# A change to a kernel

A Trainium2 kernel in raw Bass. Each change is traced through the code before it is run; then its result is given, and at the end why.

## The inputs

From the reference program:

~~~python
kernel_name = 'mk_lm_tower_d1_tok_ids2048_r4_105da2'
~~~

The reference program's inputs, by name, type and shape:

~~~text
x: int32 [16, 512]
L0_tok_emb_table: float32 [50257, 128]
L0_tok_conv_w: float32 [128, 128, 3]
L0_tok_conv_b: float32 [128]
L0_tok_spos0: float32 [128, 128]
L0_tok_spos1: float32 [128, 128]
L0_attn_Wq: float32 [512, 512]
L0_attn_bq: float32 [512]
L0_attn_Wk: float32 [512, 512]
L0_attn_bk: float32 [512]
L0_attn_Wv: float32 [512, 512]
L0_attn_bv: float32 [512]
L0_attn_Wout: float32 [512, 512]
L0_attn_bout: float32 [512]
L0_ffn_ln_gamma: float32 [512]
L0_ffn_ln_beta: float32 [512]
L0_ffn_spline_bases: float32 [64, 8, 16]
L0_ffn_spline_slopes: float32 [64, 8, 16]
L0_ffn_output_scale: float32 [64]
~~~

## The kernel

This version passes the check below. Parts that the changes do not touch are left out, as marked.

~~~python
from contextlib import ExitStack
import numpy as np
import concourse.bass as bass
from concourse import mybir
F32 = mybir.dt.float32
F32R = mybir.dt.float32r
BF16 = mybir.dt.bfloat16
I32 = mybir.dt.int32
ALU = mybir.AluOpType
ACT = mybir.ActivationFunctionType
X_AXIS = mybir.AxisListType.X
P = 128
B = 16
T = 512
C = 128
R = 4
H, DH = 16, 32
G = 4
HG = H // G
KT = T // P
SLOTS = G * KT
NT = 64
DS = 8
CL = 8
GRID = 16
LN_EPS = 1e-5
BIG = 1e30
SCORE_ROWS = 3 * DH
SHIFT_ROWS = SCORE_ROWS + 2
UNITS = [
# ... lines 31 to 47 left out
ORDER = [u for slot in UNITS for u in slot]
BANK = {name: k % 2 for k, (name, _) in enumerate(ORDER)}
PARTS = {"Q": KT, "K": KT, "V": KT, "O": KT, "C": 3}
MAX_STEPS = [[(1, s) for s in range(3, 6)], [(1, s) for s in range(6, 11)], [(1, s) for s in range(11, 16)],
             [(2, s) for s in range(0, 3)]]
LN2_SLOT = [2, 4]
NORM_SLOT = [4, 6, 9, 11]
SIGN_SLOT = [5, 7, 10, 12]
ROUTE_SLOT = [7, 9, 11, 14]
PICK_SLOT = [8, 10, 13, 15]
RELOAD_SLOT = 13
IDS_SLOT = 0
GATHER_SLOT = 3
EMBED_SLOT = 5
SEL_NORM_SLOT = [10, 13]
STATS_SLOT = [15, 1]
LN1_SLOT = 2
Z_SLOT = [3, 4]
SEL_EXP_SLOT = [9, 12]
# ... lines 67 to 69 left out
def order_of_slots():
    slots = []
    for t in range(SLOTS):
        parts = [("U", name, off, p) for name, off in UNITS[t] for p in range(PARTS.get(name[0], 1))]
        maxima = [("M", *m) for m in MAX_STEPS[t % KT]]
        rest = interleave(maxima[1:], parts)
        few = 1 if len(rest) < 8 else 2
        steps = [("S", 0), maxima[0], ("S", 1)] + rest[:2] + [("S", 2)] + rest[2:2 + few] + [("S", 3)] + rest[2 + few:]
        slots.append((steps, [("PV",), ("SUM",)]))
    ordered = []
    for steps, end in slots:
        outs = {}
        for k, (kind, *unit) in enumerate(steps):
            if kind == "U" and unit[2] == PARTS.get(unit[0][0], 1) - 1:
                at = min(k + 2, len(steps))
                for ahead in range(k + 1, at):
                    if steps[ahead][0] == "U" and BANK[steps[ahead][1]] == BANK[unit[0]]:
                        at = ahead
                        break
                outs.setdefault(at, []).append(("E", unit[0], unit[1]))
        ordered.append([s for k in range(len(steps) + 1) for s in outs.get(k, []) + steps[k:k + 1]] + end)
    return ordered
SLOT_STEPS = order_of_slots()
FRONT_LOADS = 6
CONST_LOADS = 14
AHEAD = 4
FRONT_STEPS = 5
LN1_STEPS = 8
LN2_STEPS = 19
CHOOSE_STEPS = 9
ROUTE_STEPS = 17
def run_batches(eng, batch):
    for b in range(-2, 2):
        batch(b)
    with eng.Fori(2, B - 2) as b:
        batch(b)
    for b in range(B - 2, B + 1):
        batch(b)
def preparing(b, t, slot):
    return isinstance(b, int) and b == -1 and t == slot
def present(n):
    return not isinstance(n, int) or 0 <= n < B
def wait(eng, sem, value):
    if isinstance(value, int) and value <= 0:
        return
    eng.wait_ge(sem, value)
def apart(eng, carrier):
    eng.sem_inc(carrier, 1)
def build(nc, io):
    with ExitStack() as ctx:
        def sb(name, shape, dt=F32):
            return ctx.enter_context(nc.sbuf_tensor(name, shape, dt))
        def ps(name, shape):
            return ctx.enter_context(nc.psum_tensor(name, shape, F32))
        def sem(name):
            return ctx.enter_context(nc.semaphore(name))
        q_stack = sb("q_stack", [P, G, HG, T], F32R)
        k_stack = sb("k_stack", [P, G, HG, T], F32R)
        wq = [sb(f"wq_{p}", [P, KT, T], F32R) for p in ("hi", "lo")]
        wk = [sb(f"wk_{p}", [P, KT, T], F32R) for p in ("hi", "lo")]
        wv = [sb(f"wv_{p}", [P, KT, T], F32R) for p in ("hi", "lo")]
# ... lines 131 to 133 left out
        prob = sb("prob", [P, HG, T])
        attn_t = sb("attn_t", [P, KT, T])
        back_h = sb("back_h", [P, R, T])
        h_emb = sb("h_emb", [P, 2 + T])
        h_rest = sb("h_rest", [P, R - 1, T])
# ... lines 139 to 144 left out
        xf = sb("xf", [P, 2, T])
        sign = sb("sign", [P, 2, T], BF16)
        gamma = sb("gamma", [P, T])
# ... lines 148 to 154 left out
        ident = sb("ident", [P, P])
# ... lines 156 to 183 left out
        tile_max = sb("tile_max", [P, NT])
        tile_min = sb("tile_min", [P, NT])
        iota_tile = sb("iota_tile", [P, NT])
# ... lines 187 to 189 left out
        row_base = sb("row_base", [P, B, R])
        tile_idx = sb("tile_idx", [P, B, R])
        slices = sb("slices", [P, B, R, DS])
        table = sb("table", [NT, 2 * DS * GRID + 3])
        mean_slope = sb("mean_slope", [NT, DS])
        tile_sign = sb("tile_sign", [NT, DS])
        def onehots(n):
            return xf[:, n % 2, 0:R * NT].rearrange("p (r t) -> p r t", t=NT)
        def onehot_t4(n):
            return (prob, v, attn_t, back_h)[n // 4][0:NT, n % 4, :]
        def onehot_t(n, r):
            return onehot_t4(n)[:, r * P:(r + 1) * P]
        def by_token(buf):
            return buf.rearrange("p a b -> p (a b)").rearrange("p (k j) -> p k j", j=DS)
        def grids(buf):
            return buf.rearrange("p (r j g) -> p r j g", r=R, j=DS)
        tok = gamma[:, 0:3 * B * R].rearrange("p (c k) -> p c k", c=3)
        span = gamma[:, 3 * B * R:4 * B * R]
        place = beta[:, 0:B * R].bitcast(I32).rearrange("p (b r) -> p b r", r=R)
        grid_val = gamma[:, 4 * B * R:4 * B * R + R * DS].rearrange("p (r j) -> p r j", j=DS)
        cell, above, cell_int = by_token(sel[:, :, :]), by_token(emb[:, :, :]), by_token(posenc[:, :, :].bitcast(I32))
        delta = sel_t[:, :].rearrange("p (b r j) -> p b r j", b=B, r=R)
        def work(n):
            return grids(h_rest[:, n % 2, :])
        def mask(n):
            return grids(recip[:, :] if n % 2 else h_rest[:, 2, :])
        ps_t = ps("ps_t", [P, 2, T])
        ps_m = ps("ps_m", [P, 2, T])
        ps_u = ps("ps_u", [P, 2, T])
        ps_v = ps("ps_v", [P, T])
        ps_s = ps("ps_s", [P, T])
# ... lines 221 to 258 left out
        max_ready = sem("max_ready")
# ... lines 260 to 264 left out
        prob_ready = sem("prob_ready")
        attn_mm = sem("attn_mm")
        raw_ready = sem("raw_ready")
# ... lines 268 to 279 left out
        base_out = sem("base_out")
# ... lines 281 to 284 left out
        dve_carrier = sem("dve_carrier")
        pool_carrier = sem("pool_carrier")
        sync_carrier = sem("sync_carrier")
        fin_vec = sem("fin_vec")
        fin_pe = sem("fin_pe")
        fin_tok = sem("fin_tok")
        fin_tab = sem("fin_tab")
        fin_act = sem("fin_act")
        fin_delta = sem("fin_delta")
        fin_free = sem("fin_free")
        scattered = sem("scattered")
        freed = {"EX": (h_emb_ready, 1, 1), "SEL0T": (sel_t_ready, 2, 1), "CONV": (conv_ready, 1, 1),
                 "EXT0": (ext_ready, 2, 1), "XCT": (sel_exp, 2, 2), "SEL1T": (sel_t_ready, 2, 2),
# ... lines 298 to 305 left out
        def wait_bank(pe, b, name):
            at = [u for u, _ in ORDER].index(name)
            for back in range(1, 3 * len(ORDER)):
# ... lines 309 to 311 left out
                if BANK[before] == BANK[name] and present(b + turn + offset):
                    s, per, within = freed[before]
                    wait(pe, s, (b + turn + offset) * per + within)
                    return
        def unit_bank(name):
            return ps_u[:, BANK[name], :]
        def h_tile(r):
            return h_emb[:, 2:2 + T] if r == 0 else h_rest[:, r - 1, :]
        def next_group(b, g, ahead=1):
            return (b, g + ahead) if g + ahead < G else (b + 1, g + ahead - G)
        def group_before(b, g):
            return (b, g - 1) if g > 0 else (b - 1, G - 1)
# ... lines 324 to 337 left out
                     (iota_tile[:, :], io["iota_tile"].partition_broadcast(P)),
# ... lines 339 to 355 left out
            def prepare():
                sp.wait_ge(setup_vec, 5)
                sp.dma_start(recip[0:1, :].rearrange("o (t j) -> o t j", j=DS), tile_sign[:, :]).then_inc(sign_row, 16)
# ... lines 359 to 381 left out
            def batch(b):
                for t in range(SLOTS):
                    if preparing(b, t, 0):
                        prepare()
                    for kind, name, offset in [s for s in SLOT_STEPS[t] if s[0] == "E"]:
                        n = b + offset
                        if not present(n):
                            continue
                        if name == "EX":
                            sp.wait_ge(h_emb_ready, n + 1)
                            spill(n, 0)
                        elif name in ("EXT0", "EXT1"):
                            which = int(name[-1])
                            sp.wait_ge(ext_ready, 2 * n + which + 1)
                            spill(n, 2 * which + 1)
                        elif name == "CONV":
                            sp.wait_ge(conv_ready, n + 1)
                            spill(n, 2)
                        elif name[0] in "QK":
                            to_stack(n, int(name[1]), "QK".index(name[0]))
                        elif name[:2] == "MT":
                            shift_rows(n, int(name[2]))
                    if t in NORM_SLOT and present(b - 1):
                        n, r = b - 1, NORM_SLOT.index(t)
                        sp.wait_ge(base_ready, n * R + r + 1)
                        apart(sp, sync_carrier)
                        sp.dma_start(out_rows[n, r], back_h[:, r, :]).then_inc(base_out, 16)
                    first = isinstance(b, int) and b == -2
                    if t == IDS_SLOT and present(b + 2) and not first:
                        sp.wait_ge(rows_in, 64 * (b + 2))
                        apart(sp, sync_carrier)
                        sp.dma_start(token_ids[:, :], x_ids[b + 2]).then_inc(ids_in, 16)
                    if t == RELOAD_SLOT and present(b):
                        sp.wait_ge(spilled, 64 * (b + 1))
                        apart(sp, sync_carrier)
                        wait(sp, base_out, 64 * b)
                        apart(sp, sync_carrier)
                        for r in range(R):
                            sp.dma_start(back_h[:, r, :], out_rows[b, r]).then_inc(back_in, 16)
# ... lines 421 to 425 left out
        def _(pe):
# ... lines 427 to 487 left out
            def batch(b):
                for t in range(SLOTS):
                    g, kt = divmod(t, KT)
                    if preparing(b, t, 5):
                        prepare()
                    for step in SLOT_STEPS[t]:
                        mn, mg = next_group(b, g, step[1]) if step[0] == "M" else (B, 0)
                        if present(mn):
                            s = step[2]
                            i, qt = divmod(s, KT)
                            if s == 0:
                                pe.wait_ge(q_stack_in, 80 * (G * mn + mg + 1))
                                pe.wait_ge(k_stack_in, 80 * (G * mn + mg + 1))
                            wait(pe, max_ready, 64 * mn + 16 * mg + s - 1)
                            mm(ps_m[:, s % 2, :], q_stack[0:SCORE_ROWS, mg, i, qt * P:(qt + 1) * P],
                               k_stack[0:SCORE_ROWS, mg, i, :], start=True, stop=True).then_inc(max_mm, 1)
                        elif step[0] == "S" and present(b):
                            i = step[1]
                            if kt == 0 and i == 0:
                                pe.wait_ge(shift_in, 32 * (G * b + g + 1))
                            wait(pe, prob_ready, 64 * b + 4 * t + i - 1)
                            mm(ps_t[:, i % 2, :], k_stack[0:SHIFT_ROWS, g, i, kt * P:(kt + 1) * P],
                               q_stack[0:SHIFT_ROWS, g, i, :], start=True, stop=True).then_inc(score_mm, 1)
                        elif step[0] == "U" and present(b + step[2]):
                            unit(b, step[1], b + step[2], step[3])
                        elif step[0] == "PV" and present(b):
                            if g == 0:
                                pe.wait_ge(v_ready, KT * b + kt + 1)
                            if kt == 0:
                                wait(pe, raw_ready, G * b + g)
                            for i in range(HG):
                                hh = HG * g + i
                                pe.wait_ge(prob_ready, 64 * b + 4 * t + i + 1)
                                mm(ps_v[DH * i:DH * (i + 1), :], v[:, kt, DH * hh:DH * (hh + 1)], prob[:, i, :],
                                   start=(kt == 0), stop=(kt == KT - 1))
                        elif step[0] == "SUM" and present(b):
                            for i in range(HG):
                                last = mm(ps_s[DH * i:DH * (i + 1), :], ones[:, 0:DH], prob[:, i, :],
                                          start=(kt == 0), stop=(kt == KT - 1))
                            last.then_inc(attn_mm, 1)
            def prepare():
                pe.wait_ge(sign_row, 16)
                pe.wait_ge(setup_vec, 2)
                mm(unit_bank("EX"), ones[0:1, :], recip[0:1, :], start=True, stop=True).then_inc(sign_bcast, 1)
                pe.wait_ge(setup_vec, 6)
                pe.wait_ge(weight_in, 16 * 4)
                pe.wait_ge(setup_vec, 7)
                for c in range(KT):
                    last = mm(unit_bank("EX"), sel[:, c, :], wo[:, c, :], start=(c == 0), stop=(c == KT - 1))
                last.then_inc(bias_mm, 1)
                pe.wait_ge(setup_vec, 8)
                pe.wait_ge(weight_lo, 3)
            pe.wait_ge(setup_vec, 2)
            pe.wait_ge(front_in, 16 * FRONT_LOADS)
            run_batches(pe, batch)
            pe.wait_ge(route_vec, ROUTE_STEPS * R * B)
            nc.tensor.transpose(ps_m[0:NT, 0, 0:P], tile_max[:, :], ident[:, :])
            nc.tensor.transpose(ps_m[0:NT, 1, 0:P], tile_min[:, :], ident[:, :]).then_inc(fin_pe, 1)
            for n in range(B):
                pe.wait_ge(fin_vec, 1 + n)
                if n >= 2:
                    pe.wait_ge(fin_act, n - 1)
                for r in range(R):
                    last = nc.tensor.transpose(ps_u[0:NT, n % 2, r * P:(r + 1) * P], onehots(n)[:, r, :], ident[:, :])
                last.then_inc(fin_pe, 1)
            pe.wait_ge(fin_vec, 1 + B)
            def rows_of(n):
                pe.wait_ge(fin_act, n + 1)
                for r in range(R):
                    k = 3 * (n * R + r)
                    bank = (ps_s, ps_v)[n // AHEAD % 2]
                    last = mm(bank[:, k:k + 3], onehot_t(n, r), table[:, 256:259], start=True, stop=True)
                return last
            for n in range(AHEAD):
                last = rows_of(n)
            last.then_inc(fin_tok, 1)
            for n in range(B):
                pair = (ps_t, ps_m)[n % 2]
                if n >= 2:
                    pe.wait_ge(fin_free, n - 1)
                for r in range(R):
                    last = mm(pair[:, r // 2, (r % 2) * 256:(r % 2) * 256 + 256], onehot_t(n, r), table[:, 0:256],
                              start=True, stop=True)
                last.then_inc(fin_tab, 1)
                if n + AHEAD < B:
                    last = rows_of(n + AHEAD)
                    if n % AHEAD == AHEAD - 1:
                        last.then_inc(fin_tok, 1)
        @block.scalar
        def _(act):
            a = nc.scalar.activation
            def prepare():
                act.wait_ge(weight_in, 16 * 4)
                for src, dst in ((prob, wq), (v, wk), (attn_t, wv)):
                    a(dst[0][:, :, :], src[:, :, :], ACT.Copy).then_inc(weight_hi, 1)
                act.wait_ge(const_in, 16 * CONST_LOADS)
            def z_tiles(n, half):
                act.wait_ge(ln1_pool, LN1_STEPS * (n + 1))
                act.wait_ge(spilled, 64 * (n + 1))
                for r in range(2 * half, 2 * half + 2):
                    a(h_tile(r), h_tile(r), ACT.Identity, bias=shift1[:, r:r + 1],
                      scale=rstd1[:, r:r + 1]).then_inc(z_ready, 1)
            def sel_exps(n, which, src):
                act.wait_ge(sel_max, 2 * n + which + 1)
                wait(act, front_mm, 7 * n + (2 if which else -1))
                for t in range(KT):
                    last = a(sel[:, t, :], src[:, t, :], ACT.Exp, bias=sel_stat[:, 1, t:t + 1],
# ... lines 595 to 638 left out
            def raw(n, g):
                if not present(n):
                    return
                act.wait_ge(attn_mm, 16 * n + 4 * g + 4)
                wait(act, attn_ready, G * n + g)
                a(recip[:, :], ps_s[:, :], ACT.Copy)
                wait(act, out_mm, R * n)
                a(attn_t[:, g, :], ps_v[:, :], ACT.Copy).then_inc(raw_ready, 1)
            def stages(b, t):
# ... lines 648 to 664 left out
                if present(n) and t in SIGN_SLOT:
                    r = SIGN_SLOT.index(t)
                    act.wait_ge(xf_ready, R * n + r + 1)
                    wait(act, route_vec, ROUTE_STEPS * (R * n + r - 2) + 1)
                    a(sign[:, r % 2, :], xf[:, r % 2, :], ACT.Sign).then_inc(sign_ready, 1)
            def batch(b):
                for t in range(SLOTS):
                    if preparing(b, t, 0):
                        prepare()
                    for step in SLOT_STEPS[t]:
                        if step[0] == "S" and present(b):
                            i = step[1]
                            act.wait_ge(score_mm, 64 * b + 4 * t + i + 1)
                            if i == 0:
                                wait(act, attn_mm, 16 * b + t)
                            a(prob[:, i, :], ps_t[:, i % 2, :], ACT.Exp, scale=float(DH) ** -0.5).then_inc(prob_ready, 1)
                        if step == ("S", 3):
                            stages(b, t)
                        if step == ("S", 1) and t % KT == 0:
                            raw(*group_before(b, t // KT))
                        elif step[0] == "E" and present(b + step[2]):
                            unit(b, step[1], b + step[2])
            act.wait_ge(front_in, 16 * FRONT_LOADS)
            run_batches(act, batch)
            act.wait_ge(base_out, 64 * B)
            for n in range(B):
                act.wait_ge(fin_pe, 2 + n)
                a(onehot_t4(n), ps_u[0:NT, n % 2, :], ACT.Copy).then_inc(fin_act, 1)
        @block.vector
        def _(dve):
            vec = nc.vector
            vec.memset(k_stack[SCORE_ROWS:P, :, :, :].bitcast(F32), 1.0).then_inc(setup_vec, 1)
            vec.memset(ones[:, :], 1.0)
            vec.memset(h_emb[:, 0:2], 0.0)
            vec.memset(expo[:, :], -0.5)
            vec.memset(tile_max[:, :], -BIG)
            vec.memset(tile_min[:, :], BIG).then_inc(setup_vec, 1)
            def prepare():
                dve.wait_ge(const_in, 16 * CONST_LOADS)
                vec.reduce_sum(mean_slope[:, :], table[:, 128:256].rearrange("t (j g) -> t j g", g=GRID), X_AXIS).then_inc(setup_vec, 1)
                dve.wait_ge(setup_vec, 3)
                vec.tensor_scalar(tile_sign[:, :], mean_slope[:, :], 0.0, None, ALU.is_lt).then_inc(setup_vec, 1)
                dve.wait_ge(setup_vec, 4)
                vec.scalar_tensor_tensor(tile_sign[:, :], mean_slope[:, :], 0.0, tile_sign[:, :],
                                         ALU.is_gt, ALU.subtract).then_inc(setup_vec, 1)
                dve.wait_ge(sign_bcast, 1)
                vec.tensor_copy(slope_sign[:, :], unit_bank("EX")).then_inc(setup_vec, 1)
                for c in range(KT):
                    last = vec.tensor_scalar(sel[:, c, :], ones[:, :], bv[:, c:c + 1], None, ALU.mult)
                last.then_inc(setup_vec, 1)
                dve.wait_ge(bias_mm, 1)
                vec.tensor_tensor(bout[:, :], unit_bank("EX"), bout[:, :], ALU.add).then_inc(setup_vec, 1)
                for k, (src, dst) in enumerate(((prob, wq), (v, wk), (attn_t, wv))):
                    dve.wait_ge(weight_hi, k + 1)
                    vec.tensor_tensor(dst[1][:, :, :], src[:, :, :], dst[0][:, :, :].bitcast(F32), ALU.subtract).then_inc(weight_lo, 1)
                dve.wait_ge(weight_lo, 3)
            def embed(n):
                dve.wait_ge(rows_in, 64 * (n + 1))
                vec.scalar_tensor_tensor(emb[:, :, :], emb[:, :, :], float(np.sqrt(np.float32(C))), posenc[:, :, :],
                                         ALU.mult, ALU.add).then_inc(emb_ready, 1)
# ... lines 725 to 736 left out
            def unit(b, name, n):
                bank = unit_bank(name)
                j = int(name[-1]) if name[-1].isdigit() else 0
                if name == "EX":
                    dve.wait_ge(emb_ready, n + 1)
                    selection_max(n, 0, emb[:, :, :])
                elif name == "XCT":
                    dve.wait_ge(front_mm, 7 * n + 4)
                    selection_max(n, 1, bank.rearrange("p (t c) -> p t c", t=KT))
                elif name[:2] == "ZT":
                    dve.wait_ge(z_hi, KT * n + j + 1)
                    vec.tensor_tensor(z_t[1][:, j, :], bank, z_t[0][:, j, :].bitcast(F32), ALU.subtract).then_inc(z_lo, 1)
                elif name[0] in "QK":
                    which = "QK".index(name[0])
                    dve.wait_ge(qk_hi_ready, 8 * n + 2 * j + which + 1)
                    vec.scalar_tensor_tensor(qk_part[1][:, which, :], bank, bqk[:, which, j:j + 1],
                                             qk_part[0][:, which, :].bitcast(F32), ALU.add, ALU.subtract).then_inc(qk_lo_ready, 1)
                elif name[:3] == "OUT":
                    dve.wait_ge(out_mm, R * n + j + 1)
                    dve.wait_ge(bout_added, R * n + R)
                    vec.tensor_tensor(back_h[:, j, :], bank, back_h[:, j, :], ALU.add).then_inc(h2_ready, 1)
                    dve.wait_ge(h2_ready, R * n + j + 1)
                    vec.bn_stats(stats2[:, j, :], back_h[:, j, :]).then_inc(ln2_stats, 1)
                    dve.wait_ge(ln2_stats, 2 * (R * n + j) + 1)
                    wait(dve, ln2_pool, LN2_STEPS * (2 * (n - 1) + j // 2 + 1))
                    apart(dve, dve_carrier)
                    vec.bn_aggr(mv2[:, j, :], stats2[:, j, :]).then_inc(ln2_stats, 1)
# ... lines 764 to 780 left out
                def step(ins):
                    done[0] += 1
                    ins.then_inc(route_vec, 1)
                    return first + done[0]
# ... lines 785 to 806 left out
                def step(ins):
                    done[0] += 1
                    ins.then_inc(route_vec, 1)
                    return first + done[0]
# ... lines 811 to 824 left out
            def routing(b, t):
                for slot, stage in ((PICK_SLOT, pick), (ROUTE_SLOT, route)):
                    if t in slot and present(b - 1):
                        for count in stage(b - 1, slot.index(t)):
                            yield
                            dve.wait_ge(route_vec, count)
            def batch(b):
                for t in range(SLOTS):
                    g, kt = divmod(t, KT)
                    mn, mg = next_group(b, g)
                    an, ag = group_before(b, g)
                    group = G * mn + mg
                    if t in SEL_NORM_SLOT and present(b + 2):
                        selection_norm(b + 2, SEL_NORM_SLOT.index(t))
                    if kt == KT - 1 and present(mn):
                        dve.wait_ge(max_ready, 16 * group + 16)
                        wait(dve, shift_mm, group)
                        vec.tensor_scalar(shift[:, 0:16], row_max[:, mg % 2, :], -1.0, None, ALU.mult).then_inc(shift_ready, 1)
                        dve.wait_ge(shift_ready, 2 * group + 1)
                        vec.scalar_tensor_tensor(shift[:, 16:32], row_max[:, mg % 2, :], -1.0, shift[:, 0:16].bitcast(F32),
                                                 ALU.mult, ALU.subtract).then_inc(shift_ready, 1)
                    between = routing(b, t)
                    if kt == 0:
                        normed = 0
                    norm_goal = 0 if not present(an) else HG if kt > 0 or ag == G - 1 else HG // 2
                    for step in SLOT_STEPS[t]:
                        if step[0] == "M":
                            mn, mg = next_group(b, g, step[1])
                            if present(mn):
                                k = step[2]
                                dve.wait_ge(max_mm, 64 * mn + 16 * mg + k + 1)
                                if k == 0:
                                    wait(dve, shift_ready, 2 * (G * mn + mg - 1))
                                vec.reduce_max(row_max[:, mg % 2, k:k + 1], ps_m[:, k % 2, :], X_AXIS).then_inc(max_ready, 1)
                        if step[0] == "M" or step == ("S", 3):
                            if normed < norm_goal:
                                if normed == 0:
                                    dve.wait_ge(raw_ready, G * an + ag + 1)
                                cols = slice(normed * P, (normed + 1) * P)
                                vec.reciprocal(recip[:, cols], recip[:, cols]).then_inc(recip_ready, 1)
                                normed += 1
                                if normed == HG:
                                    dve.wait_ge(recip_ready, 16 * an + 4 * ag + 4)
                                    vec.tensor_tensor(attn_t[:, ag, :], attn_t[:, ag, :], recip[:, :], ALU.mult).then_inc(attn_ready, 1)
                            else:
                                next(between, None)
                        elif step[0] == "E" and present(b + step[2]):
                            unit(b, step[1], b + step[2])
                        elif step[0] == "S" or step[0] == "U":
                            next(between, None)
                    assert normed >= norm_goal
                    for _ in between:
                        pass
                    if t == STATS_SLOT[0] and present(b + 2):
                        ln1_first(b + 2)
                    if t == STATS_SLOT[1] and present(b + 1):
                        ln1_last(b + 1)
                    if preparing(b, t, STATS_SLOT[1]):
                        prepare()
                    if t == EMBED_SLOT and present(b + 2):
                        embed(b + 2)
            dve.wait_ge(front_in, 16 * FRONT_LOADS)
            run_batches(dve, batch)
            chain_end = [0]
            def step(ins):
                ins.then_inc(fin_vec, 1)
                chain_end[0] += 1
                dve.wait_ge(fin_vec, chain_end[0])
            for n in range(B):
                if n >= 2:
                    dve.wait_ge(fin_pe, n)
                vec.tensor_tensor(onehots(n), iota_tile[:, :].unsqueeze(1).to_broadcast([P, R, NT]),
                                  tile_idx[:, n, :].unsqueeze(2).to_broadcast([P, R, NT]), ALU.is_equal).then_inc(fin_vec, 1)
                chain_end[0] += 1
            dve.wait_ge(fin_pe, 1)
            vec.reduce_max(table[:, 258:259], ps_m[0:NT, 0, 0:P], X_AXIS)
            step(vec.tensor_reduce(table[:, 257:258], ps_m[0:NT, 1, 0:P], X_AXIS, ALU.min))
            step(vec.tensor_tensor(place[:, :, :], row_base[:, :, :], tile_idx[:, :, :], ALU.add))
            def prepare_tokens(n0, n1):
                rows = slice(n0 * R, n1 * R)
                step(vec.tensor_copy(tok[:, :, rows], (ps_s, ps_v)[n0 // AHEAD % 2][:, 3 * n0 * R:3 * n1 * R].rearrange("p (k c) -> p c k", c=3)))
                low, high = (tok[:, c, rows] for c in (1, 2))
                inv = span[:, rows]
                step(vec.tensor_tensor(inv, high, low, ALU.subtract))
                step(vec.tensor_scalar(inv, inv, 1e-8, None, ALU.add))
                step(vec.reciprocal(inv, inv))
                u = by_row(slices)[:, rows]
                wide = [P, (n1 - n0) * R, DS]
                step(vec.tensor_tensor(u, u, low.unsqueeze(2).to_broadcast(wide), ALU.subtract))
                step(vec.tensor_tensor(u, u, inv.unsqueeze(2).to_broadcast(wide), ALU.mult))
                step(vec.tensor_scalar(u, u, 0.0, float(np.float32(1.0 - 1e-6)), ALU.max, ALU.min))
                step(vec.tensor_scalar(u, u, float(GRID), None, ALU.mult))
                step(vec.tensor_copy(cell_int[:, rows], u))
                step(vec.tensor_copy(cell[:, rows], cell_int[:, rows]))
                step(vec.tensor_tensor(above[:, rows], cell[:, rows], u, ALU.is_gt))
                step(vec.tensor_tensor(cell[:, rows], cell[:, rows], above[:, rows], ALU.subtract))
                step(vec.tensor_tensor(u, u, cell[:, rows], ALU.subtract))
            def by_row(buf):
                return buf[:, :, :, :].rearrange("p b r j -> p (b r) j")
            def count(ins):
                ins.then_inc(fin_vec, 1)
                chain_end[0] += 1
                return chain_end[0]
            masked_at = 0
            for n in range(B + 1):
                if n < B and n % AHEAD == 0:
                    dve.wait_ge(fin_tok, n // AHEAD + 1)
                    prepare_tokens(n, n + AHEAD)
                if n < B:
                    rows = slice(n * R, (n + 1) * R)
                    shape = [P, R, DS, GRID]
                    tab = (ps_t, ps_m)[n % 2][:, :, :].rearrange("p a (h s j g) -> p (a h) s j g", h=2, s=2, g=GRID)
                    w = work(n)
                    dve.wait_ge(fin_tab, n + 1)
                    sloped = count(vec.tensor_tensor(w, tab[:, :, 1], by_row(slices)[:, rows].unsqueeze(3).to_broadcast(shape), ALU.mult))
                    vec.tensor_tensor(mask(n), cell[:, rows].unsqueeze(3).to_broadcast(shape),
                                      iota_grid[:, :].unsqueeze(1).unsqueeze(1).to_broadcast(shape), ALU.is_equal)
                    dve.wait_ge(fin_vec, sloped)
                    based = vec.tensor_tensor(w, w, tab[:, :, 0], ALU.add)
                    based.then_inc(fin_free, 1)
                if n > 0:
                    dve.wait_ge(fin_vec, masked_at)
                    if n > 1:
                        dve.wait_ge(fin_delta, n - 1)
                    summed = count(vec.reduce_sum(grid_val[:, :, :], work(n - 1), X_AXIS))
                if n < B:
                    dve.wait_ge(fin_free, n + 1)
                    masked_now = count(vec.tensor_tensor(w, w, mask(n), ALU.mult))
                if n > 0:
                    dve.wait_ge(fin_vec, summed)
                    last_rows = slice((n - 1) * R, n * R)
                    vec.tensor_tensor(delta[:, n - 1], grid_val[:, :, :], tok[:, 0, last_rows].unsqueeze(2).to_broadcast([P, R, DS]),
                                      ALU.mult).then_inc(fin_delta, 1)
                masked_at = masked_now
        @block.gpsimd
        def _(pool):
            gp = nc.gpsimd
# ... lines 962 to 979 left out
                def step(ins):
                    done[0] += 1
                    ins.then_inc(sem_, 1)
                    pool.wait_ge(sem_, first + done[0])
# ... lines 984 to 1032 left out
            def batch(b):
                for t in range(SLOTS):
                    if t == GATHER_SLOT and present(b + 2):
                        gather(b + 2)
                    if t == LN1_SLOT and present(b + 1):
                        ln1(b + 1)
                    if preparing(b, t, SLOTS - 1):
                        prepare()
                    if present(b - 1):
                        for slot, stage in ((ROUTE_SLOT, mask_xf), (SIGN_SLOT, signed), (NORM_SLOT, affine), (LN2_SLOT, ln2)):
                            if t in slot:
                                stage(b - 1, slot.index(t))
                    if t == RELOAD_SLOT + 1 and present(b):
                        pool.wait_ge(back_in, 64 * (b + 1))
                        for r in range(R):
                            gp.tensor_tensor(back_h[:, r, :], back_h[:, r, :], bout[:, :], ALU.add).then_inc(bout_added, 1)
            def prepare():
                pool.wait_ge(setup_vec, 8)
                pool.wait_ge(const_in, 16 * CONST_LOADS)
# ... lines 1052 to 1059 left out
def kernel(**inputs):
# ... lines 1061 to 1064 left out
    half = C // 2
# ... lines 1066 to 1078 left out
        "iota_tile": tiles.astype(f32), "tile_tie": (NT // CL - 1 - tiles % (NT // CL)).astype(f32),
# ... lines 1080 to 1085 left out
    for name, a in data.items():
        a = np.ascontiguousarray(a)
        arrays[f"in_{name}"] = a
        io[name] = nc.dram_tensor(f"in_{name}", a.shape, mybir.dt.from_np(a.dtype), kind="ExternalInput").ap()
    io["out"] = nc.dram_tensor("out_h", (B, R * P, T), F32, kind="ExternalOutput").ap()
# ... lines 1091 to 1093 left out
~~~

## The check

Each version is built for the chip and then run in the instruction-level simulator with its race detector on. The run must end, and the outputs must be finite and agree with the reference within bounds. A version can fail by a data race, a semaphore race, a deadlock, NaN or inf, wrong values, a read of memory that it has not written, or a refusal by the build. The simulator fills memory that was never written with NaN and refuses most reads of bytes that still belong to an earlier tile.

## Change 1, to the kernel above

~~~diff
--- before.py
+++ after.py
@@ -56,6 +56,7 @@
 ROUTE_SLOT = [7, 9, 11, 14]
 PICK_SLOT = [8, 10, 13, 15]
 RELOAD_SLOT = 13
+HOT_SLOT = 4
 IDS_SLOT = 0
 GATHER_SLOT = 3
 EMBED_SLOT = 5
@@ -92,12 +93,12 @@
 SLOT_STEPS = order_of_slots()
 FRONT_LOADS = 6
 CONST_LOADS = 14
-AHEAD = 4
 FRONT_STEPS = 5
 LN1_STEPS = 8
 LN2_STEPS = 19
 CHOOSE_STEPS = 9
 ROUTE_STEPS = 17
+EXTENT_STEPS = 8
 def run_batches(eng, batch):
     for b in range(-2, 2):
         batch(b)
@@ -105,6 +106,11 @@
         batch(b)
     for b in range(B - 2, B + 1):
         batch(b)
+def draining(b, t):
+    if not isinstance(b, int) or b != B or t < HOT_SLOT:
+        return []
+    n_slots = SLOTS - HOT_SLOT
+    return range((t - HOT_SLOT) * (B - 1) // n_slots, (t - HOT_SLOT + 1) * (B - 1) // n_slots)
 def preparing(b, t, slot):
     return isinstance(b, int) and b == -1 and t == slot
 def present(n):
@@ -123,8 +129,6 @@
             return ctx.enter_context(nc.psum_tensor(name, shape, F32))
         def sem(name):
             return ctx.enter_context(nc.semaphore(name))
-        q_stack = sb("q_stack", [P, G, HG, T], F32R)
-        k_stack = sb("k_stack", [P, G, HG, T], F32R)
         wq = [sb(f"wq_{p}", [P, KT, T], F32R) for p in ("hi", "lo")]
         wk = [sb(f"wk_{p}", [P, KT, T], F32R) for p in ("hi", "lo")]
         wv = [sb(f"wv_{p}", [P, KT, T], F32R) for p in ("hi", "lo")]
@@ -193,20 +197,24 @@
         table = sb("table", [NT, 2 * DS * GRID + 3])
         mean_slope = sb("mean_slope", [NT, DS])
         tile_sign = sb("tile_sign", [NT, DS])
+        stacks = ExitStack()
+        q_stack = stacks.enter_context(nc.sbuf_tensor("q_stack", [P, G, HG, T], F32R))
+        k_stack = stacks.enter_context(nc.sbuf_tensor("k_stack", [P, G, HG, T], F32R))
+        stacks.close()
+        tabs = sb("tabs", [P, B * R, 2 * DS * GRID])
         def onehots(n):
-            return xf[:, n % 2, 0:R * NT].rearrange("p (r t) -> p r t", t=NT)
-        def onehot_t4(n):
-            return (prob, v, attn_t, back_h)[n // 4][0:NT, n % 4, :]
-        def onehot_t(n, r):
-            return onehot_t4(n)[:, r * P:(r + 1) * P]
+            return h_rest[:, n % 2, 0:R * NT].rearrange("p (r t) -> p r t", t=NT)
+        def onehot_t(n):
+            return (wq[0], wq[1], wk[0], wk[1])[n // 4][0:NT, n % 4, :]
+        table_part = [wv[p][0:NT, 0, 0:2 * DS * GRID] for p in (0, 1)]
+        extent = mean_slope[:, 0:2]
+        extent_part = wv[0][0:NT, 1, 0:4]
         def by_token(buf):
             return buf.rearrange("p a b -> p (a b)").rearrange("p (k j) -> p k j", j=DS)
         def grids(buf):
             return buf.rearrange("p (r j g) -> p r j g", r=R, j=DS)
-        tok = gamma[:, 0:3 * B * R].rearrange("p (c k) -> p c k", c=3)
-        span = gamma[:, 3 * B * R:4 * B * R]
+        tok = gamma[:, 0:2 * B * R].rearrange("p (k c) -> p k c", c=2)
         place = beta[:, 0:B * R].bitcast(I32).rearrange("p (b r) -> p b r", r=R)
-        grid_val = gamma[:, 4 * B * R:4 * B * R + R * DS].rearrange("p (r j) -> p r j", j=DS)
         cell, above, cell_int = by_token(sel[:, :, :]), by_token(emb[:, :, :]), by_token(posenc[:, :, :].bitcast(I32))
         delta = sel_t[:, :].rearrange("p (b r j) -> p b r j", b=B, r=R)
         def work(n):
@@ -285,13 +293,17 @@
         dve_carrier = sem("dve_carrier")
         pool_carrier = sem("pool_carrier")
         sync_carrier = sem("sync_carrier")
+        hot_ready = sem("hot_ready")
+        hot_mm = sem("hot_mm")
+        hot_t_ready = sem("hot_t_ready")
+        table_split = sem("table_split")
+        tab_mm = sem("tab_mm")
+        tab_ready = sem("tab_ready")
+        extent_mm = sem("extent_mm")
+        extent_vec = sem("extent_vec")
+        tok_mm = sem("tok_mm")
         fin_vec = sem("fin_vec")
-        fin_pe = sem("fin_pe")
-        fin_tok = sem("fin_tok")
-        fin_tab = sem("fin_tab")
-        fin_act = sem("fin_act")
         fin_delta = sem("fin_delta")
-        fin_free = sem("fin_free")
         scattered = sem("scattered")
         freed = {"EX": (h_emb_ready, 1, 1), "SEL0T": (sel_t_ready, 2, 1), "CONV": (conv_ready, 1, 1),
                  "EXT0": (ext_ready, 2, 1), "XCT": (sel_exp, 2, 2), "SEL1T": (sel_t_ready, 2, 2),
@@ -313,6 +325,8 @@
                     s, per, within = freed[before]
                     wait(pe, s, (b + turn + offset) * per + within)
                     return
+        def tab_banks(n):
+            return (ps_s[:, :], ps_v[:, :]) if n % 2 else (ps_m[:, 0, :], ps_m[:, 1, :])
         def unit_bank(name):
             return ps_u[:, BANK[name], :]
         def h_tile(r):
@@ -525,6 +539,10 @@
                                 last = mm(ps_s[DH * i:DH * (i + 1), :], ones[:, 0:DH], prob[:, i, :],
                                           start=(kt == 0), stop=(kt == KT - 1))
                             last.then_inc(attn_mm, 1)
+                    for n in draining(b, t):
+                        hot(n)
+                        if n > 0:
+                            tab_rows(n - 1)
             def prepare():
                 pe.wait_ge(sign_row, 16)
                 pe.wait_ge(setup_vec, 2)
@@ -537,42 +555,48 @@
                 last.then_inc(bias_mm, 1)
                 pe.wait_ge(setup_vec, 8)
                 pe.wait_ge(weight_lo, 3)
+            def hot(n):
+                pe.wait_ge(hot_ready, n + 1)
+                if n < 2:
+                    pe.wait_ge(prob_ready, 64 * B)
+                else:
+                    pe.wait_ge(hot_t_ready, n - 1)
+                for r in range(R):
+                    last = nc.tensor.transpose(ps_t[0:NT, n % 2, r * P:(r + 1) * P], onehots(n)[:, r, :], ident[:, :])
+                last.then_inc(hot_mm, 1)
+            def tab_rows(n):
+                pe.wait_ge(hot_t_ready, n + 1)
+                pe.wait_ge(table_split, 3)
+                if n == 0:
+                    pe.wait_ge(max_ready, 64 * B)
+                elif n == 1:
+                    pe.wait_ge(raw_ready, G * B)
+                else:
+                    pe.wait_ge(tab_ready, 2 * n - 2)
+                for r in range(R):
+                    cols = slice(r % 2 * 256, r % 2 * 256 + 256)
+                    for p in (0, 1):
+                        last = mm(tab_banks(n)[r // 2][:, cols], onehot_t(n)[:, r * P:(r + 1) * P], table_part[p],
+                                  start=(p == 0), stop=(p == 1))
+                    if r % 2 == 1:
+                        last.then_inc(tab_mm, 1)
             pe.wait_ge(setup_vec, 2)
             pe.wait_ge(front_in, 16 * FRONT_LOADS)
             run_batches(pe, batch)
             pe.wait_ge(route_vec, ROUTE_STEPS * R * B)
-            nc.tensor.transpose(ps_m[0:NT, 0, 0:P], tile_max[:, :], ident[:, :])
-            nc.tensor.transpose(ps_m[0:NT, 1, 0:P], tile_min[:, :], ident[:, :]).then_inc(fin_pe, 1)
+            nc.tensor.transpose(ps_u[0:NT, 0, 0:P], tile_min[:, :], ident[:, :])
+            nc.tensor.transpose(ps_u[0:NT, 1, 0:P], tile_max[:, :], ident[:, :]).then_inc(extent_mm, 1)
+            hot(B - 1)
+            tab_rows(B - 2)
+            pe.wait_ge(extent_vec, EXTENT_STEPS)
             for n in range(B):
-                pe.wait_ge(fin_vec, 1 + n)
-                if n >= 2:
-                    pe.wait_ge(fin_act, n - 1)
+                pe.wait_ge(hot_t_ready, n + 1)
                 for r in range(R):
-                    last = nc.tensor.transpose(ps_u[0:NT, n % 2, r * P:(r + 1) * P], onehots(n)[:, r, :], ident[:, :])
-                last.then_inc(fin_pe, 1)
-            pe.wait_ge(fin_vec, 1 + B)
-            def rows_of(n):
-                pe.wait_ge(fin_act, n + 1)
-                for r in range(R):
-                    k = 3 * (n * R + r)
-                    bank = (ps_s, ps_v)[n // AHEAD % 2]
-                    last = mm(bank[:, k:k + 3], onehot_t(n, r), table[:, 256:259], start=True, stop=True)
-                return last
-            for n in range(AHEAD):
-                last = rows_of(n)
-            last.then_inc(fin_tok, 1)
-            for n in range(B):
-                pair = (ps_t, ps_m)[n % 2]
-                if n >= 2:
-                    pe.wait_ge(fin_free, n - 1)
-                for r in range(R):
-                    last = mm(pair[:, r // 2, (r % 2) * 256:(r % 2) * 256 + 256], onehot_t(n, r), table[:, 0:256],
-                              start=True, stop=True)
-                last.then_inc(fin_tab, 1)
-                if n + AHEAD < B:
-                    last = rows_of(n + AHEAD)
-                    if n % AHEAD == AHEAD - 1:
-                        last.then_inc(fin_tok, 1)
+                    k = 4 * (n * R + r)
+                    last = mm(ps_t[:, 0, k:k + 4], onehot_t(n)[:, r * P:(r + 1) * P], extent_part, start=True, stop=True)
+                if n % (B // 2) == B // 2 - 1:
+                    last.then_inc(tok_mm, 1)
+            tab_rows(B - 1)
         @block.scalar
         def _(act):
             a = nc.scalar.activation
@@ -684,12 +708,23 @@
                             raw(*group_before(b, t // KT))
                         elif step[0] == "E" and present(b + step[2]):
                             unit(b, step[1], b + step[2])
+                    for n in draining(b, t):
+                        hot_copy(n)
+                        if n > 0:
+                            tab_copies(n - 1)
+            def hot_copy(n):
+                act.wait_ge(hot_mm, n + 1)
+                a(onehot_t(n), ps_t[0:NT, n % 2, :], ACT.Copy).then_inc(hot_t_ready, 1)
+            def tab_copies(n):
+                for half in range(2):
+                    act.wait_ge(tab_mm, 2 * n + half + 1)
+                    rows = slice(n * R + 2 * half, n * R + 2 * half + 2)
+                    a(tabs[:, rows, :].rearrange("p r c -> p (r c)"), tab_banks(n)[half], ACT.Copy).then_inc(tab_ready, 1)
             act.wait_ge(front_in, 16 * FRONT_LOADS)
             run_batches(act, batch)
-            act.wait_ge(base_out, 64 * B)
-            for n in range(B):
-                act.wait_ge(fin_pe, 2 + n)
-                a(onehot_t4(n), ps_u[0:NT, n % 2, :], ACT.Copy).then_inc(fin_act, 1)
+            hot_copy(B - 1)
+            tab_copies(B - 2)
+            tab_copies(B - 1)
         @block.vector
         def _(dve):
             vec = nc.vector
@@ -828,10 +863,24 @@
                         for count in stage(b - 1, slot.index(t)):
                             yield
                             dve.wait_ge(route_vec, count)
+            def split_table():
+                vec.tensor_scalar(table[:, 0:256], table[:, 0:256], table[:, 256:257], None, ALU.mult).then_inc(table_split, 1)
+                dve.wait_ge(table_split, 1)
+                vec.tensor_copy(table_part[0], table[:, 0:256]).then_inc(table_split, 1)
+                dve.wait_ge(table_split, 2)
+                vec.tensor_tensor(table_part[1], table[:, 0:256], table_part[0].bitcast(F32), ALU.subtract).then_inc(table_split, 1)
+            def hots(n):
+                wait(dve, hot_mm, n - 1)
+                vec.tensor_tensor(onehots(n), iota_tile[:, :].unsqueeze(1).to_broadcast([P, R, NT]),
+                                  tile_idx[:, n, :].unsqueeze(2).to_broadcast([P, R, NT]), ALU.is_equal).then_inc(hot_ready, 1)
             def batch(b):
                 for t in range(SLOTS):
                     g, kt = divmod(t, KT)
                     mn, mg = next_group(b, g)
+                    for n in draining(b, t):
+                        if n == 0:
+                            split_table()
+                        hots(n)
                     an, ag = group_before(b, g)
                     group = G * mn + mg
                     if t in SEL_NORM_SLOT and present(b + 2):
@@ -885,77 +934,75 @@
                         embed(b + 2)
             dve.wait_ge(front_in, 16 * FRONT_LOADS)
             run_batches(dve, batch)
-            chain_end = [0]
+            hots(B - 1)
+            dve.wait_ge(extent_mm, 1)
+            vec.tensor_reduce(extent[:, 0:1], ps_u[0:NT, 0, 0:P], X_AXIS, ALU.min).then_inc(extent_vec, 1)
+            vec.reduce_max(extent[:, 1:2], ps_u[0:NT, 1, 0:P], X_AXIS).then_inc(extent_vec, 1)
+            dve.wait_ge(extent_vec, 2)
+            vec.tensor_tensor(extent[:, 1:2], extent[:, 1:2], extent[:, 0:1], ALU.subtract).then_inc(extent_vec, 1)
+            dve.wait_ge(extent_vec, 3)
+            vec.tensor_scalar(extent[:, 1:2], extent[:, 1:2], 1e-8, None, ALU.add).then_inc(extent_vec, 1)
+            dve.wait_ge(extent_vec, 4)
+            vec.reciprocal(extent[:, 1:2], extent[:, 1:2]).then_inc(extent_vec, 1)
+            dve.wait_ge(extent_vec, 5)
+            vec.tensor_scalar(extent[:, 1:2], extent[:, 1:2], float(GRID), None, ALU.mult).then_inc(extent_vec, 1)
+            dve.wait_ge(extent_vec, 6)
+            vec.tensor_copy(extent_part[:, 0:2], extent).then_inc(extent_vec, 1)
+            dve.wait_ge(extent_vec, 7)
+            vec.tensor_tensor(extent_part[:, 2:4], extent, extent_part[:, 0:2].bitcast(F32), ALU.subtract).then_inc(extent_vec, 1)
+            vec.tensor_tensor(place[:, :, :], row_base[:, :, :], tile_idx[:, :, :], ALU.add).then_inc(fin_vec, 1)
+            chain_end = [1]
             def step(ins):
                 ins.then_inc(fin_vec, 1)
                 chain_end[0] += 1
                 dve.wait_ge(fin_vec, chain_end[0])
-            for n in range(B):
-                if n >= 2:
-                    dve.wait_ge(fin_pe, n)
-                vec.tensor_tensor(onehots(n), iota_tile[:, :].unsqueeze(1).to_broadcast([P, R, NT]),
-                                  tile_idx[:, n, :].unsqueeze(2).to_broadcast([P, R, NT]), ALU.is_equal).then_inc(fin_vec, 1)
+            def by_row(buf):
+                return buf[:, :, :, :].rearrange("p b r j -> p (b r) j")
+            def place_tokens(half):
+                rows = slice(half * B * R // 2, (half + 1) * B * R // 2)
+                found = ps_t[:, 0, 0:4 * B * R].rearrange("p (k c) -> p k c", c=4)[:, rows, :]
+                dve.wait_ge(tok_mm, half + 1)
+                vec.tensor_copy(tok[:, rows, :], found[:, :, 2:4]).then_inc(fin_vec, 1)
                 chain_end[0] += 1
-            dve.wait_ge(fin_pe, 1)
-            vec.reduce_max(table[:, 258:259], ps_m[0:NT, 0, 0:P], X_AXIS)
-            step(vec.tensor_reduce(table[:, 257:258], ps_m[0:NT, 1, 0:P], X_AXIS, ALU.min))
-            step(vec.tensor_tensor(place[:, :, :], row_base[:, :, :], tile_idx[:, :, :], ALU.add))
-            def prepare_tokens(n0, n1):
-                rows = slice(n0 * R, n1 * R)
-                step(vec.tensor_copy(tok[:, :, rows], (ps_s, ps_v)[n0 // AHEAD % 2][:, 3 * n0 * R:3 * n1 * R].rearrange("p (k c) -> p c k", c=3)))
-                low, high = (tok[:, c, rows] for c in (1, 2))
-                inv = span[:, rows]
-                step(vec.tensor_tensor(inv, high, low, ALU.subtract))
-                step(vec.tensor_scalar(inv, inv, 1e-8, None, ALU.add))
-                step(vec.reciprocal(inv, inv))
+                dve.wait_ge(fin_vec, chain_end[0])
+                step(vec.tensor_tensor(tok[:, rows, :], tok[:, rows, :], found[:, :, 0:2], ALU.add))
+                low, scale = (tok[:, rows, c:c + 1].to_broadcast([P, B * R // 2, DS]) for c in (0, 1))
                 u = by_row(slices)[:, rows]
-                wide = [P, (n1 - n0) * R, DS]
-                step(vec.tensor_tensor(u, u, low.unsqueeze(2).to_broadcast(wide), ALU.subtract))
-                step(vec.tensor_tensor(u, u, inv.unsqueeze(2).to_broadcast(wide), ALU.mult))
-                step(vec.tensor_scalar(u, u, 0.0, float(np.float32(1.0 - 1e-6)), ALU.max, ALU.min))
-                step(vec.tensor_scalar(u, u, float(GRID), None, ALU.mult))
+                step(vec.tensor_tensor(u, u, low, ALU.subtract))
+                step(vec.tensor_tensor(u, u, scale, ALU.mult))
+                step(vec.tensor_scalar(u, u, 0.0, GRID * float(np.float32(1.0 - 1e-6)), ALU.max, ALU.min))
                 step(vec.tensor_copy(cell_int[:, rows], u))
                 step(vec.tensor_copy(cell[:, rows], cell_int[:, rows]))
                 step(vec.tensor_tensor(above[:, rows], cell[:, rows], u, ALU.is_gt))
                 step(vec.tensor_tensor(cell[:, rows], cell[:, rows], above[:, rows], ALU.subtract))
                 step(vec.tensor_tensor(u, u, cell[:, rows], ALU.subtract))
-            def by_row(buf):
-                return buf[:, :, :, :].rearrange("p b r j -> p (b r) j")
             def count(ins):
                 ins.then_inc(fin_vec, 1)
                 chain_end[0] += 1
                 return chain_end[0]
             masked_at = 0
             for n in range(B + 1):
-                if n < B and n % AHEAD == 0:
-                    dve.wait_ge(fin_tok, n // AHEAD + 1)
-                    prepare_tokens(n, n + AHEAD)
+                if n % (B // 2) == 0 and n < B:
+                    place_tokens(n // (B // 2))
                 if n < B:
                     rows = slice(n * R, (n + 1) * R)
                     shape = [P, R, DS, GRID]
-                    tab = (ps_t, ps_m)[n % 2][:, :, :].rearrange("p a (h s j g) -> p (a h) s j g", h=2, s=2, g=GRID)
+                    tab = tabs[:, rows, :].rearrange("p r (s j g) -> p r s j g", s=2, g=GRID)
                     w = work(n)
-                    dve.wait_ge(fin_tab, n + 1)
+                    dve.wait_ge(tab_ready, 2 * n + 2)
                     sloped = count(vec.tensor_tensor(w, tab[:, :, 1], by_row(slices)[:, rows].unsqueeze(3).to_broadcast(shape), ALU.mult))
                     vec.tensor_tensor(mask(n), cell[:, rows].unsqueeze(3).to_broadcast(shape),
                                       iota_grid[:, :].unsqueeze(1).unsqueeze(1).to_broadcast(shape), ALU.is_equal)
                     dve.wait_ge(fin_vec, sloped)
-                    based = vec.tensor_tensor(w, w, tab[:, :, 0], ALU.add)
-                    based.then_inc(fin_free, 1)
+                    based = count(vec.tensor_tensor(w, w, tab[:, :, 0], ALU.add))
                 if n > 0:
                     dve.wait_ge(fin_vec, masked_at)
-                    if n > 1:
-                        dve.wait_ge(fin_delta, n - 1)
-                    summed = count(vec.reduce_sum(grid_val[:, :, :], work(n - 1), X_AXIS))
+                    vec.reduce_sum(delta[:, n - 1], work(n - 1), X_AXIS).then_inc(fin_delta, 1)
                 if n < B:
-                    dve.wait_ge(fin_free, n + 1)
-                    masked_now = count(vec.tensor_tensor(w, w, mask(n), ALU.mult))
+                    dve.wait_ge(fin_vec, based)
+                    masked_at = count(vec.tensor_tensor(w, w, mask(n), ALU.mult))
                 if n > 0:
-                    dve.wait_ge(fin_vec, summed)
-                    last_rows = slice((n - 1) * R, n * R)
-                    vec.tensor_tensor(delta[:, n - 1], grid_val[:, :, :], tok[:, 0, last_rows].unsqueeze(2).to_broadcast([P, R, DS]),
-                                      ALU.mult).then_inc(fin_delta, 1)
-                masked_at = masked_now
+                    dve.wait_ge(fin_delta, n)
         @block.gpsimd
         def _(pool):
             gp = nc.gpsimd
~~~

### Trace

**Step 1. Hunks in order.**
- Constants: `HOT_SLOT = 4`, `EXTENT_STEPS = 8` added, `AHEAD` removed.
- `draining(b, t)`: batches 0..14 spread over slots 4..15 of the pass `b == B`.
- `q_stack`, `k_stack` move into `stacks`, which is closed; `tabs` is allocated next.
- Views: `onehots` from `xf` to `h_rest`; `onehot_t` in `wq`/`wk`; `table_part`, `extent_part` in `wv`; `extent` in `mean_slope`; `tok` loses a column; `span`, `grid_val` go.
- Semaphores: nine added, five `fin_*` removed. `tab_banks`: `ps_m` for even n, `ps_s`/`ps_v` for odd.
- PE: `hot`, `tab_rows`, then an extent loop into `ps_t[:, 0, ...]`.
- ACT: `hot_copy`, `tab_copies`; the wait on `base_out` goes.
- DVE: `split_table`, `hots`, an extent chain, `place_tokens`, a shorter tail loop.

**Step 2. `draining`.** 15 batches over 12 slots: t=4 gives `range(0, 1)`, t=5 gives `range(1, 2)`, t=7 gives `range(3, 5)`, t=15 gives `range(13, 15)`. Batch 15 comes after `run_batches` on PE, ACT and DVE. A loop register gives `[]` through the `isinstance` test. Coverage is complete.

**Step 3. Does `tabs` overwrite a live stack?** Each stack is 4·4·512·4 = 32768 bytes per partition, together 65536; `tabs` is 64·256·4 = 65536. SBUF need does not grow from this. First write: `tab_copies(0)` after `tab_mm`, incremented by a PE matmul that PE issues in pass B. Scores need `present(b)`, false at 16, and maxima need `present(mn)`, false too. The Trainium skill says matmuls start and complete in program order, so every stack read is over, and PE had waited for the stack loads. Closed by `act.wait_ge(tab_mm, 2 * n + half + 1)`.

**Step 4. One-hots in `h_rest`, at b = 16.** `hots(n)` waits `hot_mm >= n - 1`: n=0,1 none; n=2 needs 1, so the transposes of batch 0 are over; n=14 needs 13, covering batch 12. Earlier users of `h_rest` are the front of batch 15, spilled and normalised (`act.wait_ge(spilled, 64 * (n + 1))`) before its `ZT` units, for which DVE waits on `z_hi`. The tail's `work(0)` overwrites `onehots(14)` only after `tok_mm` 1, and PE reaches that behind `hot(15)`. `tile_idx` for batch n was routed in pass n+1; for n ≤ 14 that is pass 15 at latest. The producing lines inside `pick`/`route` are left out, but `for _ in between` makes DVE finish each generator and its waits. No fault here.

**Step 5. Weights reused.** `split_table` writes `wv` at t=4 of pass 16. At t=0 `group_before(16, 0)` is (15, 3), so DVE waited for `raw_ready` 64; ACT raised that after `attn_mm` 256, so PE is past every V unit. `hot_copy` writes `wq`/`wk` after `hot_mm`, behind all Q and K matmuls in PE order. Four slices of four T-columns hold n=0..15. `table_part` is written under `table_split` 1, 2, 3, and PE waits for 3. Column 256 is the scale that formerly came through `tok[:, 0]`, now multiplied into the table; a split into high and low parts keeps precision.

**Step 6. PSUM in `hot` and `tab_rows`.** `hot(0)` and `hot(1)` wait `prob_ready` 1024, and the last score exponent makes 64·15+60+4 = 1024. `hot(7)` waits `hot_t_ready` 6, the copy of batch 5 from the same bank. `tab_rows(0)` waits `max_ready` 1024 for `ps_m`; `tab_rows(1)` waits `raw_ready` 64 for `ps_s`/`ps_v`; `tab_rows(8)` waits `tab_ready` 14, both halves of batch 6. Inside a bank, columns 0:256 finish their pair before `start` for 256:512 clears the bits, so nothing partial is lost. `tab_mm` is raised at r=1 and r=3, each time the last matmul of one bank; ACT reads the first bank while PE writes the second. These are bank-clean.

**Step 7. Can the drain deadlock?** DVE's `hots(n)` at a slot start needs `hot(n - 2)`; with two per slot (n=3,4 at t=7) it needs batch 2, issued by PE at t=6. PE's `hot(4)` needs ACT's copy of batch 2, also t=6. ACT's SIGN at t=7 precedes its copies and depends on Pool's slot-6 affine, whose body is left out. No cycle shows.

**Step 8. Extent chain.** Eight increments: min, max, subtract, add, reciprocal, scale, copy, subtract; this equals `EXTENT_STEPS`. Empty tiles give finite ±1e30, and one-hot zeros times that are zero. `ps_u` is written after `route_vec` 1088, behind the OUT evacuations on DVE.

**Step 9. Extent matmuls: is bank 0 of `ps_t` free at the start?** `hot(14)` used bank 0. `tab_rows(14)` waits `hot_t_ready` 15, so its copy is over. Yes.

**Step 10. Is the bank free of PE while DVE reads it?** PE writes `ps_t[:, 0, k:k + 4]` with k = 4·(4n + r): n=0..7 covers columns 0..127, n=8..15 covers 128..255, all 128 partitions, all bank 0. At n=7 comes `last.then_inc(tok_mm, 1)`. PE then goes to n=8, whose only wait is `pe.wait_ge(hot_t_ready, 9)`, already met since 15 was seen in step 9. So matmuls for n=8..14 (28 of them), then n=15, follow at once.

DVE, finished with its extent chain and `place`, sits at `dve.wait_ge(tok_mm, half + 1)` with half=0. It passes and issues `vec.tensor_copy(tok[:, rows, :], found[:, :, 2:4])`, then a `tensor_tensor` with `found[:, :, 0:2]`. Both read columns 0..127 of bank 0. Nothing holds PE until those reads finish: no semaphore from DVE is waited for by PE after `extent_vec`.

The columns are disjoint, so is it harmless? The Trainium skill says a PE write against a VectorE read of one bank and quadrant collides even at disjoint columns, raising `PSUM_COLLISION` and spoiling the read. The removed code alternated banks with `(ps_s, ps_v)[n // AHEAD % 2]`, and `fin_free` held PE before a bank's next reuse. Both protections are gone. The second half is safe: after `tok_mm` 2 PE only runs `tab_rows(15)`, in `ps_s`/`ps_v`.

**Step 11. Remaining places.** The `base_out` wait that went from ACT had ordered the final deltas after the base rows; the scatter's waits are left out, so no finding is made. `place` is now at `fin_vec` 1, earlier than any old threshold; later counts still grow past 18. In the tail's loop `tab_ready` 2n+2 orders the reads of `tabs`, the `sloped` and `based` waits order each in-place use of `w`, and `masked_at` the `reduce_sum`.

**Step 12. Weighing.** Counts, aliasing and drain order hold. One fault stands: PE writes the second half of the extent rows into bank 0 of `ps_t` while DVE reads the first half from that bank, unordered on every schedule. The forecast is a PSUM bank conflict, reported as a data race.

Verdict before the run: it fails with a data race (chance of passing: 13 in 100).

### Result

The version failed with a data race.

~~~text
PsumBankConflict: PSUM bank conflict (core 0): DVE READ(ps_t) and the earlier PE WRITE(ps_t) both use PSUM bank 0, partitions 0-31, and nothing orders them: the earlier instruction is PE instruction #7553 and engine DVE is only synchronized with PE instructions through #7535.
Prior Instruction I-5219 :  PE Matmult out=[dt.float32@ps_t_set+196:[[1024, 128], [1, 4]]] in=[dt.float32r@wv_hi_set+512:[[2048, 64], [1, 4]], dt.float32r@wk_lo_set+128:[[2048, 64], [1, 128]]] start_tensor_calc=True stop_tensor_calc=True tile_size=(64, 128) tile_position=(0, 0) 
Current Instruction I-9853 : DVE TensorCopy wait:S[tok_mm]>=1 out=[dt.float32@gamma_set:[[512, 128], [1, 64]]] in=[dt.float32@ps_t_set+2:[[1024, 128], [4, 32], [1, 2]]]  update:S[fin_vec]++1
~~~

## Trying a fix

Step 10 found this fault. In the message the PE write at `ps_t+196` is n=12, r=1, and its #7553 lies 18 matmuls past #7535, the `tok_mm` 1 matmul at column 124. The DVE read is the `found[:, :, 2:4]` copy. The halves need separate banks.

~~~diff
--- before.py
+++ after.py
@@ -591,8 +591,8 @@
             pe.wait_ge(extent_vec, EXTENT_STEPS)
             for n in range(B):
-                pe.wait_ge(hot_t_ready, n + 1)
+                pe.wait_ge(hot_t_ready, n + 1 if n < B // 2 else B)
                 for r in range(R):
                     k = 4 * (n * R + r)
-                    last = mm(ps_t[:, 0, k:k + 4], onehot_t(n)[:, r * P:(r + 1) * P], extent_part, start=True, stop=True)
+                    last = mm(ps_t[:, n // (B // 2), k:k + 4], onehot_t(n)[:, r * P:(r + 1) * P], extent_part, start=True, stop=True)
                 if n % (B // 2) == B // 2 - 1:
                     last.then_inc(tok_mm, 1)
@@ -961,5 +961,5 @@
             def place_tokens(half):
                 rows = slice(half * B * R // 2, (half + 1) * B * R // 2)
-                found = ps_t[:, 0, 0:4 * B * R].rearrange("p (k c) -> p k c", c=4)[:, rows, :]
+                found = ps_t[:, half, 0:4 * B * R].rearrange("p (k c) -> p k c", c=4)[:, rows, :]
                 dve.wait_ge(tok_mm, half + 1)
                 vec.tensor_copy(tok[:, rows, :], found[:, :, 2:4]).then_inc(fin_vec, 1)
~~~

PE now writes n=8..15 into bank 1 while DVE reads bank 0. Bank 1 last held the transposes of `hot(15)`; the wait for `hot_t_ready` 16 puts their ACT copy first, and that copy needs only `hot_mm` 16, so no cycle arises. DVE reads bank 1 after `tok_mm` 2, when PE writes only `ps_s` and `ps_v`. Columns and counts are unchanged. The remaining risk is a fault hidden behind this one, chiefly in the left-out scatter waits on Pool. Chance of passing: 84 in 100.

The patched version passed the check.

The pass confirms that separate banks, with the wait for `hot_t_ready` 16, remove the reported conflict in the simulator; the patched version was not run on a chip. The patch cures the fault and gives up batches 8 to 14 running beside ACT's copy of batch 15. "The halves need separate banks" is too strong: a PE wait for DVE's first-half reads would also order them. No run tested the new wait alone.

## Why change 1 failed

The deciding rule comes from the message: two engines that access one bank and the same partitions must be ordered. Before the change, token rows alternated banks and `fin_free` ordered reuse. On a chip, overlapping accesses would go wrong: the Trainium skill's PSUM page says a TensorE write against a VectorE read in one bank and quadrant raises `PSUM_COLLISION`, disjoint columns included, and mostly returns wrong data (not run).

The trace in hindsight. The trace's forecast was right, and step 10 decided it. Its count of 28 matmuls for batches 8 to 14 is correct.

Two slips in step 10. The first: "then n=15, follow at once". Batch 15 waits for `hot_t_ready` 16, while only 15 had been seen. The fault does not need it. The second: "no semaphore from DVE is waited for by PE after `extent_vec`". `tab_rows(B - 1)` waits for `table_split` 3, which DVE raises; but that wait comes after all the extent matmuls and was already met at `tab_rows(0)`, so it does not hold PE for the reads.

Two smaller slips change nothing in the forecast. Step 5 has `table_part` written under `table_split` 1, 2 and 3, but the first increment belongs to the multiply into `table`; the two parts are written at 2 and 3. Step 11 calls `fin_vec` 1 "earlier than any old threshold", but the removed PE loop waited for `fin_vec` from 1 upward; what holds is that `place` stood at 18 before.

Step 7's dependence of SIGN on "Pool's slot-6 affine" and step 8's "behind the OUT evacuations" rest in part on left-out lines. The patched version keeps the drain, the stack aliasing, the extent chain and the missing `base_out` wait of step 11, so its pass settles those doubts for the simulator. The trace named no second fault.

To carry over. When a change lets one engine access part of a PSUM result while another still works on the rest, check that the two parts lie in different banks or in different 32-partition quadrants, or that a wait orders the accesses; disjoint columns are not enough. When moving a part to another bank, check that bank's earlier accesses too.
